# A change to a kernel

A Trainium2 kernel in raw Bass. Each change is traced through the code before it is run; then its result is given, and at the end why.

## The inputs

The reference program's inputs, by name, type and shape:

~~~text
x: float32 [32, 512, 512]
condB_dt: float32 [32]
itok_B_0_15: int32 [32]
L0_cond_A_grid: float32 [2, 512, 512]
L0_cond_B_grid: float32 [3, 512, 512]
L1_cond_down_W: float32 [128, 512]
L1_cond_down_b: float32 [128]
L1_cond_up_W: float32 [512, 128]
L1_cond_up_b: float32 [512]
L1_cond_expert_W: float32 [16, 128, 128]
L1_cond_expert_b: float32 [16, 128]
L1_cond_domain_emb: float32 [16, 128]
L1_cond_ln_gamma: float32 [512]
L1_cond_ln_beta: float32 [512]
~~~

## The kernel

This version passes the check below. Lines that stand in the diff are not repeated here, as marked.

~~~python
import concourse.bass as bass
from concourse import mybir
from contextlib import ExitStack
def stencil_adapter_kernel(nc, x, dt_b, expert_id, A_grid, B_grid, down_W, down_b, up_W, up_b,
                           expert_W, expert_b, domain_emb, ln_gamma, ln_beta, out):
    fp32, i32 = mybir.dt.float32, mybir.dt.int32
    ALU, ACT, AX = mybir.AluOpType, mybir.ActivationFunctionType, mybir.AxisListType
    NB, S, DD = x.shape
    A, E = down_b.shape[0], expert_b.shape[0]
    P = 128
# ... lines 11 to 16 stand in the diff
    V_UPB, V_DOWNB = ROWS, ROWS + CB
    GRAD = (3.0, -3.0, 1.0, 0.0)
    GRAD2 = (4.0, -6.0, 4.0, -1.0)
    EDGE = (-3.0, 4.0, -1.0)
    x_v = x.rearrange("b (p t) d -> b p (t d)", t=T)
    out_v = out.rearrange("b (p t) d -> b p (t d)", t=T)
    grid_v = [g.rearrange("c (p t) d -> c p t d", t=T) for g in (A_grid, B_grid)]
    comb_dram = nc.dram_tensor("comb_dram", [ROWS, P, DD + CB], fp32, kind="Internal").ap()
    ctx = ExitStack()
    with ctx:
        def sb(name, shape, dt=fp32):
            return ctx.enter_context(nc.sbuf_tensor(name, shape, dt))
        def pb(name, shape):
            return ctx.enter_context(nc.psum_tensor(name, shape, fp32))
        def sem(name):
            return ctx.enter_context(nc.semaphore(name))
        c_xp, c_xm, c_yp, c_ym, c_c, c_z = (sb(n, [P, T, DD]) for n in ("c_xp", "c_xm", "c_yp", "c_ym", "c_c", "c_z"))
        c_yghost = sb("c_yghost", [P, 2, T, 4])
# ... lines 35 to 41 stand in the diff
        vecT = sb("vecT", [P, P])
# ... lines 43 to 48 stand in the diff
        U, V, Yp, Ym, C = (sb(n, [P, 2, T, H]) for n in ("U", "V", "Yp", "Ym", "C"))
        Z = sb("Z", [P, T, DD])
        D = sb("D", [P, T, H])
        yg_part = sb("yg_part", [P, 2, T, 4])
        de_part = sb("de_part", [P, 2, T, 3])
        xT = sb("xT", [P, CB, S])
        xbT = sb("xbT", [P, CB, S])
        hT = sb("hT", [A, S])
        comb = sb("comb", [P, 2, DD + CB])
        total = sb("total", [P, 4, 2])
        neg_mean = sb("neg_mean", [P, 4, 2])
        squares = sb("squares", [P, 4, 2])
        spent = sb("spent", [P, 2, DD])
        var = sb("var", [P, 4, 2])
# ... lines 63 to 73 stand in the diff
        upN = U[:, 1, :, :].rearrange("p t h -> p (t h)")[:, 0:DD]
        vec_a = V[:, 0, 0, 0:P]
        vec_b = V[:, 1, 0, 0:P]
        expert = sb("expert", [A, 2, A])
# ... lines 78 to 91 stand in the diff
        comb_stored = [sem(f"comb_stored{k}") for k in range(2)]
        stored = [sem(f"stored{n}") for n in range(4)]
# ... lines 94 to 101 stand in the diff
            with eng.Fori(LEAD // 2, NB // 2 - 1) as i:
                body(i * 2, 0)
                body(i * 2 + 1, 1)
            body(NB - 2, 0), body(NB - 1, 1)
        def pair_of(b, k, h, back):
            q = b * 2 + (h - back)
            return (q, (2 * k + h - back) % 4) if known(q, 0) else None
# ... lines 109 to 127 stand in the diff
                sp.dma_start(expert[:, k, :], expert_W[i * 2 + k]).then_inc(expert_in[k], 16)
            def comb_stores(i, k):
                sp.wait_ge(s["comb_sb_ready"], i * 2 + (k + 1))
                sp.dma_start(comb_dram[i * 2 + k], comb[:, k, :]).then_inc(comb_stored[k], 16)
            for k in range(2):
                expert_loads(0, k)
            with sp.Fori(1, E // 2) as i:
                for k in range(2):
                    expert_loads(i, k)
                    comb_stores(i - 1, k)
            for k in range(2):
                comb_stores(E // 2 - 1, k)
            for k in range(2):
                comb_stores(E // 2, k)
# ... lines 142 to 151 stand in the diff
                src = g[:, n, :, :].rearrange("p a d -> p (a d)")
                sp.dma_start(out_v[bass.ds(b2, 1), :, th * 2 * DD:(th + 1) * 2 * DD].rearrange("a p d -> p (a d)"),
                             src).then_inc(stored[n], 16)
# ... lines 155 to 166 stand in the diff
                            sp.wait_ge(s["out_ready"], (b - back) * 2 + (th + 1))
                            store_pair((b - back, th), (2 * (k - back) + th) % 4)
            all_batches(sp, body)
            for q in range(2 * NB - 5, 2 * NB):
                sp.wait_ge(s["out_ready"], q + 1)
                store_pair((q // 2, q % 2), q % 4)
            for n in range(4):
                sp.wait_ge(stored[n], 16 * (NB // 2))
        @block.gpsimd
        def _(pool):
            pool.memset(wide[:, :], 0.0).then_inc(s["seeded"], 1)
            for tile, value in ((minus_half, -0.5), (one_over_d, 1.0 / DD), (eps, EPS)):
                pool.memset(tile[:, :], value).then_inc(s["seeded"], 1)
# ... lines 180 to 201 stand in the diff
                pool.wait_ge(s["var_done"], q + 1)
                pool.tensor_tensor(out=var_eps[:, n, :], in0=var[:, n, :], in1=eps[:, :], op=ALU.add).then_inc(s["ve_done"], 1)
                pool.wait_ge(s["ve_done"], q + 1)
                pool.tensor_tensor(out=rstd[:, n, :], in0=var_eps[:, n, :], in1=minus_half[:, :], op=ALU.pow).then_inc(s["rstd_ready"], 1)
            def body(b, k):
                for h in range(2):
                    products(b, k, h)
            all_batches(pool, body)
            for q in range(2 * NB - 5, 2 * NB):
                inverse_deviation(q, q % 4)
        @block.scalar
# ... lines 213 to 219 stand in the diff
            act.wait_ge(s["zeroed"], 3)
            act.dma_start(vec_a[0:E, :], expert_b).then_inc(s["vecs_in"], 16)
            act.dma_start(vec_b[0:E, :], domain_emb).then_inc(s["vecs_in"], 16)
            act.dma_start(vec_b[KEEP0:KEEP0 + 1, :], domain_emb[0:1, :]).then_inc(s["vecs_in"], 16)
# ... lines 224 to 253 stand in the diff
                act.activation(comb[:, k, DD:DD + CB], biasT[:, :, bass.ds(i * 2 + k, 1)].rearrange("p c a -> p (c a)"), ACT.Copy)
                act.activation(comb[:, k, 0:DD], src, ACT.Copy).then_inc(s["comb_sb_ready"], 1)
            def comb_row(i, k):
                act.wait_ge(s["comb_ps_ready"], i * 2 + (k + 1))
                comb_out(i, k, y_ps[2 + k][:, :])
            for k in range(2):
                comb_row(0, k)
            with act.Fori(1, E // 2) as i:
                for k in range(2):
                    comb_row(i, k)
            for k in range(2):
                comb_out(E // 2, k, upT[:, :])
            def statistics(q, n):
                if known(q):
                    act.wait_ge(s["squares_done"], q * 2)
                for j in range(2):
                    act.wait_ge(s["y_ready"], q * 2 + (j + 1))
                    act.activation(spent[:, j, :], y_ps[2 * (n % 2) + j][:, :], ACT.Identity,
                                   accum_out=total[:, n, j:j + 1]).then_inc(s["total_done"], 1)
                act.wait_ge(s["total_done"], q * 2 + 2)
                act.activation(neg_mean[:, n, :], total[:, n, :], ACT.Copy, scale=-1.0 / DD).then_inc(s["mean_done"], 1)
                act.wait_ge(s["mean_done"], q + 1)
                for j in range(2):
                    act.activation(spent[:, j, :], y_ps[2 * (n % 2) + j][:, :], ACT.Square, bias=neg_mean[:, n, j:j + 1],
# ... lines 278 to 283 stand in the diff
                    act.wait_ge(s["h_ready"], b + 0)
                    act.wait_ge(s["xb_ready"], b * CB)
                for c in range(CB):
# ... lines 287 to 295 stand in the diff
                act.wait_ge(s["x_taken"], b * CB + CB)
# ... lines 297 to 308 stand in the diff
            pe.wait_ge(s["wide_ready"], 1)
            pe.wait_ge(s["down_in"], 16)
            for c in range(CB):
                last = pe.transpose(x_ps[0][:, c * P:c * P + P], downN[:, c * P:c * P + P], ident)
            last.then_inc(s["weights_t"], 1)
            pe.wait_ge(s["up_in"], 16)
            for c in range(CB):
# ... lines 316 to 322 stand in the diff
                last = pe.matmul(y_ps[0][:, c * P:c * P + ROWS], upT[:, c * P:c * P + P], vecT[:, 0:ROWS], start=True, stop=True)
            last.then_inc(s["bias_ps"], 1)
            def comb_row(i, k):
                pe.wait_ge(expert_in[k], i * 16 + 16)
                if known(i):
                    pe.wait_ge(s["comb_sb_ready"], i * 2 + (k - 1))
                pe.matmul(y_ps[2 + k][:, :], expert[:, k, :], upT[:, :], start=True, stop=True).then_inc(s["comb_ps_ready"], 1)
            for k in range(2):
                comb_row(0, k)
            with pe.Fori(1, E // 2) as i:
                for k in range(2):
                    comb_row(i, k)
            def stencil(b, k, h):
                if h == 0:
                    pe.wait_ge(f_in[k], batch_loads(b, k))
# ... lines 338 to 346 stand in the diff
                    for t in range(T):
                        add(f[:, k, t, cols], t, start=(t == 0))
                    for t in range(T):
                        add(C[:, h, t, loc], t)
                    for t in range(T):
                        add(Yp[:, h, t, loc], t)
                    for t in range(T):
                        add(Ym[:, h, t, loc], t)
                    for t in range(T):
                        add(U[:, h, t, loc], (t - 1) % T, shift_up if t == 0 else None)
                    for t in range(T):
# ... lines 358 to 364 stand in the diff
                for t in (2 * th, 2 * th + 1):
                    if t == 0:
                        pe.wait_ge(s["hid_ready"], b + 1)
                        pe.wait_ge(comb_in[k], batch_combs(b, k))
                        pe.wait_ge(s["xb_ready"], b * CB + CB)
                    if known(b):
                        pe.wait_ge(s["g_done"], (b - 1) * T + (t + 1))
                    pe.matmul(y_ps[t][:, :], hT[:, t * P:t * P + P], comb[:, k, 0:DD], start=True, stop=False, skip_group_check=True)
                    for c in range(CB):
# ... lines 374 to 392 stand in the diff
        @block.vector
        def _(dve):
            dve.memset(vec_a, 0.0).then_inc(s["zeroed"], 1)
# ... lines 396 to 407 stand in the diff
            dve.wait_ge(s["idx_step"], 3)
            dve.tensor_tensor(out=idx_w[:, 3, :], in0=idx_w[:, 0, :], in1=idx_w[:, 1, :], op=ALU.add).then_inc(s["idx_step"], 1)
            dve.wait_ge(s["idx_step"], 4)
# ... lines 411 to 417 stand in the diff
                    r = j if side == 0 else 3 - j
                    col = j if side == 0 else DD - 4 + j
                    sign = 1.0 if side == 0 else -1.0
                    w = c_yghost[:, side, :, j]
                    dve.tensor_scalar(w, c_yp[:, :, col], 0.5 * GRAD2[r], None, ALU.mult).then_inc(s["edge_ready"], 1)
                    n_edge += 1
                    if GRAD[r]:
                        dve.wait_ge(s["edge_ready"], n_edge)
# ... lines 426 to 463 stand in the diff
                                                  op0=ALU.mult, op1=ALU.mult))
                    step(dve.scalar_tensor_tensor(out=rb0[:, r, :], in0=rb0[:, r, :], scalar=w_grad2[:, r:r + 1], in1=rf[:, r, :],
# ... lines 466 to 478 stand in the diff
                    step(dve.tensor_scalar(e, z[:, col:col + 1], -sign * EDGE[0], None, ALU.mult))
                    settle()
                    for jj, wgt in ((j1, EDGE[1]), (j2, EDGE[2])):
# ... lines 482 to 488 stand in the diff
                dve.wait_ge(s["u_ready"], b + 1)
                if known(b):
                    dve.wait_ge(s["x_ready"], (b - 1) * CB + (2 * h + 2))
                z0, z1 = (0, H + 1) if h == 0 else (H + 1, DD)
                dve.tensor_tensor(out=Z[:, :, z0:z1], in0=u[:, k, :, z0:z1], in1=c_z[:, :, z0:z1], op=ALU.mult).then_inc(s["z_done"], 1)
# ... lines 494 to 500 stand in the diff
                else:
                    dve.tensor_tensor(out=D[:, :, 0:H - 1], in0=Z[:, :, H + 1:DD], in1=Z[:, :, H - 1:DD - 2], op=ALU.subtract).then_inc(s["d_done"], 1)
                dve.wait_ge(s["edge_parts"], n + 1)
# ... lines 504 to 515 stand in the diff
                for j in range(2):
                    dve.wait_ge(s["squares_done"], q * 2 + (j + 1))
                    dve.scalar_tensor_tensor(out=g[:, n, j, :], in0=y_ps[2 * (n % 2) + j][:, :], scalar=neg_mean[:, n, j:j + 1],
                                             in1=gamma[:, :], op0=ALU.add, op1=ALU.mult).then_inc(s["g_done"], 1)
            def finish(q, n):
                dve.wait_ge(s["rstd_ready"], q + 1)
                dve.wait_ge(s["g_done"], q * 2 + 2)
                for j in range(2):
                    last = dve.scalar_tensor_tensor(out=g[:, n, j, :], in0=g[:, n, j, :], scalar=rstd[:, n, j:j + 1], in1=beta[:, :],
                                                    op0=ALU.mult, op1=ALU.add)
                last.then_inc(s["out_ready"], 1)
            def norm_slot(b, k, h):
                for back, what in ((4, centre), (5, finish)):
                    q = pair_of(b, k, h, back)
                    if q:
                        what(*q)
            def body(b, k):
                for h in range(2):
                    row_terms(b, k, h)
                    if isinstance(b, int) and (b, h) == (0, 0):
# ... lines 536 to 541 stand in the diff
                if q < 2 * NB:
                    centre(q, q % 4)
                finish(q - 1, (q - 1) % 4)
_INS = ['x', 'condB_dt', 'itok_B_0_15', 'L0_cond_A_grid', 'L0_cond_B_grid', 'L1_cond_down_W', 'L1_cond_down_b',
        'L1_cond_up_W', 'L1_cond_up_b', 'L1_cond_expert_W', 'L1_cond_expert_b', 'L1_cond_domain_emb',
        'L1_cond_ln_gamma', 'L1_cond_ln_beta']
def kernel(**inputs):
    import numpy as _np
    import concourse.bacc as _bacc
    from concourse import mybir as _mybir
    from concourse.bass_utils import run_bass_kernel_spmd as _run
    nc = _bacc.Bacc("TRN2", target_bir_lowering=False, num_devices=1)
    arrays, args = {}, []
    for name in _INS:
        a = _np.ascontiguousarray(inputs[name])
        arrays[f"in_{name}_dram"] = a
        args.append(nc.dram_tensor(f"in_{name}_dram", a.shape, _mybir.dt.from_np(a.dtype), kind="ExternalInput").ap())
    args.append(nc.dram_tensor("out_0_dram", inputs["x"].shape, _mybir.dt.float32, kind="ExternalOutput").ap())
    stencil_adapter_kernel(nc, *args)
    r = _run(nc, [arrays], core_ids=[0])
    return r.results[0]["out_0_dram"]
~~~

## The check

Each version is built for the chip and then run in the instruction-level simulator with its race detector on. The run must end, and the outputs must be finite and agree with the reference within bounds. A version can fail by a data race, a semaphore race, a deadlock, NaN or inf, wrong values, a read of memory that it has not written, or a refusal by the build. The simulator fills memory that was never written with NaN and refuses most reads of bytes that still belong to an earlier tile.

## Change 1, to the kernel above

~~~diff
--- before.py
+++ after.py
@@ -11,6 +11,7 @@
     T = S // P
     CB = DD // P
     H = DD // 2
+    EDGE_OPS = 20
     LEAD = 4
     EPS = 1e-5
     KEEP0, KEEPN, ROWS = E, E + 1, E + 2
@@ -35,7 +36,7 @@
         c_dedge = sb("c_dedge", [P, 2, T, 3])
         wide = sb("wide", [P, P + 4])
         ident, shift_up, shift_down = wide[:, 2:P + 2], wide[:, 3:P + 3], wide[:, 1:P + 1]
-        dts = sb("dts", [P, NB])
+        dts = sb("dts", [P, 2])
         gamma, beta = sb("gamma", [P, DD]), sb("beta", [P, DD])
         downT = sb("downT", [P, CB, A])
         upT = sb("upT", [A, DD])
@@ -43,6 +44,7 @@
         biasT = sb("biasT", [P, CB, ROWS])
         rows = sb("rows", [1, NB], i32)
         ghosts = sb("ghosts", [P, DD])
+        picks = sb("picks", [P, 2 * NB])
         minus_half, one_over_d, eps = (sb(n, [P, 2]) for n in ("minus_half", "one_over_d", "eps"))
         f = sb("f", [P, 2, T, DD])
         u = sb("u", [P, 2, T, DD])
@@ -63,11 +65,10 @@
         var_eps = sb("var_eps", [P, 4, 2])
         rstd = sb("rstd", [P, 4, 2])
         g = sb("g", [P, 4, 2, DD])
-        rf = sb("rf", [2 * NB, T, DD])
-        rb2 = sb("rb2", [2 * NB, T, DD])
-        ra0, rb0 = xT[0:2 * NB, :, :], xbT[0:2 * NB, :, :]
-        w_grad, w_grad2, w_z = (sb(n, [2 * NB, 4]) for n in ("w_grad", "w_grad2", "w_z"))
-        dt2 = sb("dt2", [2 * NB, 1])
+        rf, rb2 = (sb(n, [P, 2, DD]) for n in ("rf", "rb2"))
+        ra0, rb0 = xT[:, 0:2, :], xbT[:, 0:2, :]
+        w_grad, w_grad2, w_z = (sb(n, [P, 2]) for n in ("w_grad", "w_grad2", "w_z"))
+        dt2 = sb("dt2", [P, 1])
         halfX, halfY = g[:, 0:2, :, :], g[:, 2:4, :, :]
         flat = lambda v: v.rearrange("p a b d -> p (a b d)")
         downN = U[:, 0, :, :].rearrange("p t h -> p (t h)")[:, 0:DD]
@@ -78,14 +79,15 @@
         idx_i = sb("idx_i", [1, NB], i32)
         idx_w = sb("idx_w", [1, 4, NB])
         x_ps = [pb(f"x_ps{n}", [P, S]) for n in range(2)]
-        h_ps = pb("h_ps", [A, S])
+        u_ps = pb("u_ps", [P, T, H])
         y_ps = [pb(f"y_ps{n}", [P, DD]) for n in range(T)]
-        names = ("grid_in small_in border_in vecs_in zeroed seeded wide_ready down_in up_in "
-                 "half_ready coef_ready edge_ready weights_t weights_ready vec_sum vec_t vec_ready bias_ps bias_ready "
+        names = ("small_in border_in vecs_in zeroed seeded wide_ready down_in up_in "
+                 "half_ready sum_ready c_ready z_ready coef_ready edge_ready weights_t weights_ready vec_sum vec_t vec_ready bias_ps bias_ready "
                  "comb_ps_ready comb_sb_ready border_step ghosts_ready idx_step rows_ready "
-                 "u_ready z_done d_done xp_done edge_parts edges_done xm_done uv_done y_done "
+                 "picks_ready u_ready u_ps_ready z_done d_done xp_done edge_parts edges_done xm_done uv_done y_done "
                  "x_ready x_taken xb_ready h_ready hid_ready y_ready total_done mean_done squares_done g_done var_done ve_done rstd_ready out_ready")
         s = {n: sem(n) for n in names.split()}
+        grid_in = {n: sem(f"grid_in_{n}") for n in ("A0", "B0", "A1", "B1", "B2")}
         f_in = [sem(f"f_in{k}") for k in range(2)]
         comb_in = [sem(f"comb_in{k}") for k in range(2)]
         expert_in = [sem(f"expert_in{k}") for k in range(2)]
@@ -94,8 +96,9 @@
         def known(n, least=1):
             return not isinstance(n, int) or n >= least
         def batch_loads(b, k):
+            return (b - k) * 16 + 32
+        def batch_combs(b, k):
             return (b - k) * 8 + 16
-        batch_combs = batch_loads
         def all_batches(eng, body):
             for b in range(LEAD):
                 body(b, b % 2)
@@ -109,19 +112,24 @@
         block = ctx.enter_context(nc.Block())
         @block.sync
         def _(sp):
-            sp.dma_start(c_ym[:, :, :], grid_v[0][1]).then_inc(s["grid_in"], 16)
-            sp.dma_start(c_yp[:, :, :], grid_v[1][1]).then_inc(s["grid_in"], 16)
-            sp.dma_start(c_xp[:, :, :], grid_v[1][0]).then_inc(s["grid_in"], 16)
-            sp.dma_start(c_xm[:, :, :], grid_v[0][0]).then_inc(s["grid_in"], 16)
-            sp.dma_start(c_z[:, :, :], grid_v[1][2]).then_inc(s["grid_in"], 16)
+            sp.dma_start(c_xp[:, :, :], grid_v[1][0]).then_inc(grid_in["B0"], 16)
+            sp.dma_start(c_xm[:, :, :], grid_v[0][0]).then_inc(grid_in["A0"], 16)
+            sp.dma_start(c_yp[:, :, :], grid_v[1][1]).then_inc(grid_in["B1"], 16)
+            sp.dma_start(c_ym[:, :, :], grid_v[0][1]).then_inc(grid_in["A1"], 16)
             sp.dma_start(f[:, 0, :, :], x_v[0]).then_inc(f_in[0], 16)
+            sp.dma_start(dts[:, 0:1], dt_b[0:1].partition_broadcast(P)).then_inc(f_in[0], 16)
+            sp.dma_start(c_z[:, :, :], grid_v[1][2]).then_inc(grid_in["B2"], 16)
+            for m in range(2):
+                for side in range(2):
+                    r0 = 2 * m + (0, S - 4)[side]
+                    p0 = 2 * NB * m + NB * side
+                    p1 = p0 + NB
+                    sp.dma_start(rf[p0:p1, :, :], x[:, r0:r0 + 2, :]).then_inc(s["border_in"], 16)
+                    sp.dma_start(dt2[p0:p1, :], dt_b.rearrange("(b a) -> b a", a=1)).then_inc(s["border_in"], 16)
+                    for dst, src in ((ra0[p0:p1], A_grid[0]), (rb0[p0:p1], B_grid[0]), (rb2[p0:p1, :, :], B_grid[2])):
+                        sp.dma_start(dst, src[r0:r0 + 2, :].partition_broadcast(NB)).then_inc(s["border_in"], 16)
             sp.dma_start(f[:, 1, :, :], x_v[1]).then_inc(f_in[1], 16)
-            for side, r0 in ((0, 0), (1, S - 4)):
-                p0, p1 = side * NB, (side + 1) * NB
-                sp.dma_start(rf[p0:p1, :, :], x[:, r0:r0 + 4, :]).then_inc(s["border_in"], 16)
-                sp.dma_start(dt2[p0:p1, :], dt_b.rearrange("(b a) -> b a", a=1)).then_inc(s["border_in"], 16)
-                for dst, src in ((ra0[p0:p1], A_grid[0]), (rb0[p0:p1], B_grid[0]), (rb2[p0:p1, :, :], B_grid[2])):
-                    sp.dma_start(dst, src[r0:r0 + 4, :].partition_broadcast(NB)).then_inc(s["border_in"], 16)
+            sp.dma_start(dts[:, 1:2], dt_b[1:2].partition_broadcast(P)).then_inc(f_in[1], 16)
             def expert_loads(i, k):
                 if known(i):
                     sp.wait_ge(s["comb_ps_ready"], i * 2 + (k - 1))
@@ -142,10 +150,11 @@
             for k in range(2):
                 sp.wait_ge(comb_stored[k], 16 * (E // 2 + 1))
             sp.wait_ge(s["rows_ready"], 1)
-            def load_comb(b, k):
-                e = sp.value_load(rows[0:1, bass.ds(b, 1)], min_val=0, max_val=ROWS - 1)
+            def table_row(b):
+                return sp.value_load(rows[0:1, bass.ds(b, 1)], min_val=0, max_val=ROWS - 1)
+            def load_comb(e, k):
                 sp.dma_start(comb[:, k, :], comb_dram[bass.ds(e, 1), :, :].rearrange("a p d -> p (a d)")).then_inc(comb_in[k], 16)
-            load_comb(0, 0)
+            load_comb(table_row(0), 0)
             def store_pair(q, slot):
                 b2, th = q
                 n = slot
@@ -155,12 +164,15 @@
             def body(b, k):
                 last = isinstance(b, int) and b == NB - 1
                 if not last:
+                    e = table_row(b + 1)
                     if known(b):
+                        following = b + 1 if isinstance(b, int) else sp.snap(b + 1)
                         sp.wait_ge(s["x_ready"], b * CB)
-                        sp.dma_start(f[:, 1 - k, :, :], x_v[bass.ds(b + 1, 1), :, :].rearrange("a p d -> p (a d)")
+                        sp.dma_start(f[:, 1 - k, :, :], x_v[bass.ds(following, 1), :, :].rearrange("a p d -> p (a d)")
                                      ).then_inc(f_in[1 - k], 16)
+                        sp.dma_start(dts[:, 1 - k:2 - k], dt_b[bass.ds(following, 1)].partition_broadcast(P)).then_inc(f_in[1 - k], 16)
                         sp.wait_ge(s["y_ready"], b * T)
-                    load_comb(b + 1, 1 - k)
+                    load_comb(e, 1 - k)
                 if known(b, 2):
                     for back, th in ((3, 1), (2, 0)):
                         if known(b, back):
@@ -180,22 +192,27 @@
             pool.wait_ge(s["seeded"], 1)
             pool.affine_select(out=wide[:, :], in_=wide[:, :], compare_op=ALU.not_equal, fill=1.0,
                                base=2, pattern=[[-1, P + 4]], channel_multiplier=1).then_inc(s["wide_ready"], 1)
-            pool.wait_ge(s["coef_ready"], 6)
-            pool.wait_ge(s["vec_t"], 1)
+            pool.wait_ge(s["half_ready"], 2)
+            pool.tensor_tensor(out=c_c[:, :, :], in0=halfX.rearrange("p a b d -> p (a b) d"), in1=halfY.rearrange("p a b d -> p (a b) d"),
+                               op=ALU.add).then_inc(s["sum_ready"], 1)
+            pool.wait_ge(s["coef_ready"], 4)
             def products(b, k, h):
                 J = slice(H * h, H * h + H)
                 pool.wait_ge(s["u_ready"], b + 1)
                 if known(b):
                     pool.wait_ge(s["x_ready"], (b - 1) * CB + (2 * h + 2))
-                pool.tensor_tensor(out=V[:, h, :, :], in0=u[:, k, :, J], in1=c_xm[:, :, J], op=ALU.mult).then_inc(s["xm_done"], 1)
+                a, lo, n = (1, 0, H - 1) if h == 0 else (0, H - 1, H)
+                pool.tensor_tensor(out=Ym[:, h, :, a:a + n], in0=u[:, k, :, lo:lo + n], in1=c_ym[:, :, lo:lo + n], op=ALU.mult)
                 q = pair_of(b, k, h, 5)
                 if q:
                     inverse_deviation(*q)
-                a, lo, n = (1, 0, H - 1) if h == 0 else (0, H - 1, H)
-                pool.tensor_tensor(out=Ym[:, h, :, a:a + n], in0=u[:, k, :, lo:lo + n], in1=c_ym[:, :, lo:lo + n], op=ALU.mult)
                 lo, n = (1, H) if h == 0 else (H + 1, H - 1)
-                pool.tensor_tensor(out=Yp[:, h, :, 0:n], in0=u[:, k, :, lo:lo + n], in1=c_yp[:, :, lo:lo + n], op=ALU.mult)
-                pool.tensor_tensor(out=C[:, h, :, :], in0=u[:, k, :, J], in1=c_c[:, :, J], op=ALU.mult).then_inc(s["y_done"], 1)
+                last = pool.tensor_tensor(out=Yp[:, h, :, 0:n], in0=u[:, k, :, lo:lo + n], in1=c_yp[:, :, lo:lo + n], op=ALU.mult)
+                if h == 0:
+                    if isinstance(b, int) and b == 0:
+                        pool.wait_ge(s["c_ready"], 1)
+                    last = pool.tensor_tensor(out=C[:, h, :, :], in0=u[:, k, :, J], in1=c_c[:, :, J], op=ALU.mult)
+                last.then_inc(s["y_done"], 1)
             def inverse_deviation(q, n):
                 pool.wait_ge(s["squares_done"], q * 2 + 2)
                 pool.tensor_tensor(out=var[:, n, :], in0=squares[:, n, :], in1=one_over_d[:, :], op=ALU.mult).then_inc(s["var_done"], 1)
@@ -213,7 +230,6 @@
         def _(act):
             act.dma_start(downN, down_W).then_inc(s["down_in"], 16)
             act.dma_start(upN.rearrange("p (c a) -> p c a", c=CB), up_W.rearrange("(c p) a -> p c a", p=P)).then_inc(s["up_in"], 16)
-            act.dma_start(dts[:, :], dt_b.partition_broadcast(P)).then_inc(s["small_in"], 16)
             act.dma_start(idx_i[:, :], expert_id.rearrange("(a b) -> a b", a=1)).then_inc(s["small_in"], 16)
             act.dma_start(gamma[:, :], ln_gamma.partition_broadcast(P)).then_inc(s["small_in"], 16)
             act.dma_start(beta[:, :], ln_beta.partition_broadcast(P)).then_inc(s["small_in"], 16)
@@ -224,30 +240,40 @@
             act.dma_start(vec_b[KEEPN:KEEPN + 1, :], domain_emb[E - 1:E, :]).then_inc(s["vecs_in"], 16)
             act.dma_start(vec_b[V_UPB:V_UPB + CB, :], up_b.rearrange("(c p) -> c p", p=P)).then_inc(s["vecs_in"], 16)
             act.dma_start(vec_b[V_DOWNB:V_DOWNB + 1, :], down_b.rearrange("(a p) -> a p", a=1)).then_inc(s["vecs_in"], 16)
-            act.wait_ge(s["grid_in"], 80)
+            act.wait_ge(grid_in["B0"], 16)
+            act.activation(flat(halfX), c_xp[:, :, :].rearrange("p t d -> p (t d)"), ACT.Copy, scale=0.5).then_inc(s["half_ready"], 1)
+            act.wait_ge(grid_in["B1"], 16)
             act.activation(flat(halfY), c_yp[:, :, :].rearrange("p t d -> p (t d)"), ACT.Copy, scale=0.5).then_inc(s["half_ready"], 1)
-            act.activation(flat(halfX), c_xp[:, :, :].rearrange("p t d -> p (t d)"), ACT.Copy, scale=0.5).then_inc(s["half_ready"], 1)
             def scale_by_dt(b, k):
                 act.wait_ge(f_in[k], batch_loads(b, k))
                 if known(b, 2):
                     act.wait_ge(s["uv_done"], (b - 1) * 2)
                     act.wait_ge(s["y_done"], (b - 1) * 2)
                 act.activation(u[:, k, :, :].rearrange("p t d -> p (t d)"), f[:, k, :, :].rearrange("p t d -> p (t d)"),
-                               ACT.Copy, scale=dts[:, bass.ds(b, 1)]).then_inc(s["u_ready"], 1)
+                               ACT.Copy, scale=dts[:, k:k + 1]).then_inc(s["u_ready"], 1)
+            def scale_half(b, k, h):
+                if known(b) or h:
+                    act.wait_ge(s["uv_done"], b * 2 + h)
+                act.activation(u_ps[:, :, :], f[:, k, :, H * h:H * h + H], ACT.Copy,
+                               scale=dts[:, k:k + 1]).then_inc(s["u_ps_ready"], 1)
+            scale_by_dt(0, 0)
+            scale_half(0, 0, 0)
+            act.wait_ge(s["edge_ready"], EDGE_OPS)
+            act.activation(c_z[:, :, :].rearrange("p t d -> p (t d)"), c_z[:, :, :].rearrange("p t d -> p (t d)"), ACT.Copy, scale=0.25).then_inc(s["z_ready"], 1)
+            act.wait_ge(s["sum_ready"], 1)
+            act.activation(c_c[:, :, :].rearrange("p t d -> p (t d)"), c_c[:, :, :].rearrange("p t d -> p (t d)"), ACT.Copy, scale=-2.0).then_inc(s["c_ready"], 1)
             act.wait_ge(s["weights_t"], 1)
             act.activation(downT[:, :, :].rearrange("p c a -> p (c a)"), x_ps[0][:, :], ACT.Copy).then_inc(s["weights_ready"], 1)
             act.wait_ge(s["weights_t"], 2)
             act.activation(upT[:, :], x_ps[1][:, :], ACT.Copy).then_inc(s["weights_ready"], 1)
             act.wait_ge(s["vec_t"], 1)
-            act.activation(vecT[:, :], h_ps[:, 0:P], ACT.Copy).then_inc(s["vec_ready"], 1)
+            act.activation(vecT[:, :], y_ps[1][:, 0:P], ACT.Copy).then_inc(s["vec_ready"], 1)
             act.wait_ge(s["vec_ready"], 1)
             act.wait_ge(s["bias_ps"], 1)
             for c in range(CB):
                 act.activation(biasT[:, c, :], y_ps[0][:, c * P:c * P + ROWS], ACT.Identity,
                                bias=vecT[:, V_UPB + c:V_UPB + c + 1]).then_inc(s["bias_ready"], 1)
             act.wait_ge(s["bias_ready"], CB)
-            act.wait_ge(s["small_in"], 64)
-            scale_by_dt(0, 0)
             def comb_out(i, k, src):
                 if known(i):
                     act.wait_ge(comb_stored[k], i * 16)
@@ -278,6 +304,9 @@
                                    accum_out=squares[:, n, j:j + 1]).then_inc(s["squares_done"], 1)
             def body(b, k):
                 last = isinstance(b, int) and b == NB - 1
+                scale_half(b, k, 1)
+                if known(b, 2):
+                    statistics((b - 2) * 2 + 1, (2 * k + 1) % 4)
                 if not last:
                     scale_by_dt(b + 1, 1 - k)
                 if known(b):
@@ -287,9 +316,12 @@
                     act.wait_ge(s["x_ready"], b * CB + (c + 1))
                     if isinstance(b, int) and b == 0 and c == 0:
                         act.wait_ge(s["ghosts_ready"], 1)
-                    act.activation(xT[:, c, :], x_ps[c % 2][:, :], ACT.Relu).then_inc(s["x_taken"], 1)
-                    if c == 1 and known(b):
-                        statistics((b - 1) * 2, (2 * (k - 1)) % 4)
+                    act.activation(xT[:, c, :], x_ps[(c + k) % 2][:, :], ACT.Relu).then_inc(s["x_taken"], 1)
+                    if c == 1:
+                        if known(b):
+                            statistics((b - 1) * 2, (2 * (k - 1)) % 4)
+                        if not last:
+                            scale_half(b + 1, 1 - k, 0)
                 act.wait_ge(comb_in[k], batch_combs(b, k))
                 if known(b):
                     act.wait_ge(s["y_ready"], b * T)
@@ -297,12 +329,10 @@
                 for c in range(CB):
                     act.activation(xbT[:, c, :], xT[:, c, :], ACT.Identity,
                                    bias=comb[:, k, DD + c:DD + c + 1]).then_inc(s["xb_ready"], 1)
-                if known(b):
-                    statistics((b - 1) * 2 + 1, (2 * (k - 1) + 1) % 4)
                 act.wait_ge(s["h_ready"], b + 1)
-                act.activation(hT[:, :], h_ps[:, :], ACT.Gelu, bias=vecT[:, V_DOWNB:V_DOWNB + 1]).then_inc(s["hid_ready"], 1)
+                act.activation(hT[:, :], x_ps[(CB + k) % 2][:, :], ACT.Gelu, bias=vecT[:, V_DOWNB:V_DOWNB + 1]).then_inc(s["hid_ready"], 1)
             all_batches(act, body)
-            for q in range(2 * NB - 2, 2 * NB):
+            for q in range(2 * NB - 3, 2 * NB):
                 statistics(q, q % 4)
         @block.tensor
         def _(pe):
@@ -316,7 +346,7 @@
                 last = pe.transpose(x_ps[1][:, c * P:c * P + P], upN[:, c * P:c * P + P], ident)
             last.then_inc(s["weights_t"], 1)
             pe.wait_ge(s["vec_sum"], 1)
-            pe.transpose(h_ps[:, 0:P], vec_a, ident).then_inc(s["vec_t"], 1)
+            pe.transpose(y_ps[1][:, 0:P], vec_a, ident).then_inc(s["vec_t"], 1)
             pe.wait_ge(s["weights_ready"], 2)
             pe.wait_ge(s["vec_ready"], 1)
             for c in range(CB):
@@ -338,9 +368,11 @@
                 pe.wait_ge(s["y_done"], b * 2 + (h + 1))
                 pe.wait_ge(s["uv_done"], b * 2 + (h + 1))
                 for c in (2 * h, 2 * h + 1):
-                    if known(b) or c >= 2:
+                    if c >= 2:
                         pe.wait_ge(s["x_taken"], b * CB + (c - 1))
-                    bank, cols, loc = x_ps[c % 2], slice(c * P, c * P + P), slice((c % 2) * P, (c % 2) * P + P)
+                    elif known(b):
+                        pe.wait_ge(*((s["x_taken"], b * CB), (s["hid_ready"], b + 0))[c])
+                    bank, cols, loc = x_ps[(c + k) % 2], slice(c * P, c * P + P), slice((c % 2) * P, (c % 2) * P + P)
                     def add(term, t_out, shift=None, start=False):
                         pe.matmul(bank[:, t_out * P:t_out * P + P], term, ident if shift is None else shift, start=start, stop=False,
                                   is_transpose=(shift is None), skip_group_check=True)
@@ -358,7 +390,7 @@
                         add(V[:, h, t, loc], (t + 1) % T, shift_down if t == T - 1 else None)
                     if isinstance(b, int) and b == 0 and c == 0:
                         pe.wait_ge(s["ghosts_ready"], 1)
-                    pick = wide[:, 2:P + 2].rearrange("p (s b) -> p b s", b=NB)[:, bass.ds(b, 1), 0:2].rearrange("p a s -> p (a s)")
+                    pick = picks[:, :].rearrange("p (s b) -> p b s", b=NB)[:, bass.ds(b, 1), :].rearrange("p a s -> p (a s)")
                     pe.matmul(bank[:, 0:S:S - 1], ghosts[:, cols], pick, start=False, stop=True,
                               skip_group_check=True).then_inc(s["x_ready"], 1)
             def up(b, k, th):
@@ -374,19 +406,17 @@
                         last = pe.matmul(y_ps[t][:, c * P:c * P + P], xbT[:, c, t * P:t * P + P], ident, start=False,
                                          stop=(c == CB - 1), is_transpose=True, skip_group_check=True)
                     last.then_inc(s["y_ready"], 1)
-            def down(b):
+            def down(b, k):
                 pe.wait_ge(s["x_taken"], b * CB + CB)
-                if known(b):
-                    pe.wait_ge(s["hid_ready"], b + 0)
                 for c in range(CB):
-                    last = pe.matmul(h_ps[:, :], downT[:, c, :], xT[:, c, :], start=(c == 0), stop=(c == CB - 1))
+                    last = pe.matmul(x_ps[(CB + k) % 2][:, :], downT[:, c, :], xT[:, c, :], start=(c == 0), stop=(c == CB - 1))
                 last.then_inc(s["h_ready"], 1)
             def body(b, k):
                 for h in range(2):
                     stencil(b, k, h)
                     if known(b):
                         up(b - 1, 1 - k, h)
-                down(b)
+                down(b, k)
             all_batches(pe, body)
             for th in range(2):
                 up(NB - 1, 1, th)
@@ -396,12 +426,15 @@
             dve.memset(vec_b, 0.0).then_inc(s["zeroed"], 1)
             dve.memset(ghosts[:, :], 0.0).then_inc(s["zeroed"], 1)
             for r in range(4):
+                p0, col = 2 * NB * (r // 2), slice(r % 2, r % 2 + 1)
                 for w, first, last, scale in ((w_grad, GRAD[r], -GRAD[3 - r], 0.5), (w_grad2, GRAD2[r], GRAD2[3 - r], 0.5),
                                               (w_z, GRAD[r], -GRAD[3 - r], 0.25)):
-                    dve.memset(w[0:NB, r:r + 1], first * scale)
-                    dve.memset(w[NB:2 * NB, r:r + 1], last * scale).then_inc(s["border_step"], 1)
+                    dve.memset(w[p0:p0 + NB, col], first * scale)
+                    dve.memset(w[p0 + NB:p0 + 2 * NB, col], last * scale).then_inc(s["border_step"], 1)
             n_border = [12]
-            dve.wait_ge(s["small_in"], 64)
+            dve.wait_ge(s["wide_ready"], 1)
+            dve.tensor_tensor(out=picks[:, :], in0=ident[:, 0:2 * NB], in1=ident[:, 2 * NB:4 * NB], op=ALU.add).then_inc(s["picks_ready"], 1)
+            dve.wait_ge(s["small_in"], 48)
             dve.tensor_scalar(idx_w[:, 0, :], idx_i[:, :], 0.0, float(E - 1), ALU.max, ALU.min).then_inc(s["idx_step"], 1)
             dve.tensor_scalar(idx_w[:, 1, :], idx_i[:, :], 0.0, float(KEEP0), ALU.is_lt, ALU.mult).then_inc(s["idx_step"], 1)
             dve.tensor_scalar(idx_w[:, 2, :], idx_i[:, :], float(E - 1), float(KEEPN - (E - 1)), ALU.is_gt, ALU.mult).then_inc(s["idx_step"], 1)
@@ -411,7 +444,18 @@
             dve.tensor_tensor(out=rows[:, :], in0=idx_w[:, 3, :], in1=idx_w[:, 2, :], op=ALU.add).then_inc(s["rows_ready"], 1)
             dve.wait_ge(s["vecs_in"], 96)
             dve.tensor_tensor(out=vec_a, in0=vec_a, in1=vec_b, op=ALU.add).then_inc(s["vec_sum"], 1)
-            dve.wait_ge(s["grid_in"], 80)
+            def grids(plus, minus, half, n):
+                hv = half.rearrange("p a b d -> p (a b) d")
+                dve.wait_ge(s["half_ready"], n + 1)
+                dve.scalar_tensor_tensor(out=plus[:, :, :], in0=minus[:, :, :], scalar=-0.5, in1=hv,
+                                         op0=ALU.mult, op1=ALU.add).then_inc(s["coef_ready"], 1)
+                dve.wait_ge(s["coef_ready"], 1 + 2 * n)
+                dve.scalar_tensor_tensor(out=minus[:, :, :], in0=minus[:, :, :], scalar=0.5, in1=hv,
+                                         op0=ALU.mult, op1=ALU.add).then_inc(s["coef_ready"], 1)
+            dve.wait_ge(grid_in["A0"], 16)
+            grids(c_xp, c_xm, halfX, 0)
+            dve.wait_ge(grid_in["A1"], 16)
+            dve.wait_ge(grid_in["B1"], 16)
             n_edge = 0
             for side in range(2):
                 for j in range(4):
@@ -426,38 +470,31 @@
                         dve.scalar_tensor_tensor(out=w, in0=c_ym[:, :, col], scalar=0.5 * sign * GRAD[r], in1=w,
                                                  op0=ALU.mult, op1=ALU.add).then_inc(s["edge_ready"], 1)
                         n_edge += 1
+            dve.wait_ge(s["edge_ready"], n_edge)
+            grids(c_yp, c_ym, halfY, 1)
+            dve.wait_ge(grid_in["B2"], 16)
+            for side in range(2):
                 for j in range(3):
                     r = j if side == 0 else 2 - j
                     col = j if side == 0 else DD - 3 + j
                     sign = 1.0 if side == 0 else -1.0
                     dve.tensor_scalar(c_dedge[:, side, :, j], c_z[:, :, col], 0.25 * sign * EDGE[r], None, ALU.mult).then_inc(s["edge_ready"], 1)
                     n_edge += 1
-            dve.wait_ge(s["edge_ready"], n_edge)
-            dve.scalar_tensor_tensor(out=c_c[:, :, :], in0=c_xp[:, :, :], scalar=-1.0, in1=c_yp[:, :, :],
-                                     op0=ALU.mult, op1=ALU.subtract).then_inc(s["coef_ready"], 1)
-            dve.tensor_scalar(c_z[:, :, :], c_z[:, :, :], 0.25, None, ALU.mult).then_inc(s["coef_ready"], 1)
-            dve.wait_ge(s["coef_ready"], 2)
-            for n, (plus, minus, half) in enumerate(((c_yp, c_ym, halfY), (c_xp, c_xm, halfX))):
-                dve.wait_ge(s["half_ready"], n + 1)
-                hv = half.rearrange("p a b d -> p (a b) d")
-                dve.scalar_tensor_tensor(out=plus[:, :, :], in0=minus[:, :, :], scalar=-0.5, in1=hv,
-                                         op0=ALU.mult, op1=ALU.add).then_inc(s["coef_ready"], 1)
-                dve.wait_ge(s["coef_ready"], 3 + 2 * n)
-                dve.scalar_tensor_tensor(out=minus[:, :, :], in0=minus[:, :, :], scalar=0.5, in1=hv,
-                                         op0=ALU.mult, op1=ALU.add).then_inc(s["coef_ready"], 1)
-            dve.wait_ge(s["coef_ready"], 6)
+            assert n_edge == EDGE_OPS
+            dve.wait_ge(s["edge_ready"], EDGE_OPS)
+            dve.wait_ge(s["coef_ready"], 4)
+            dve.wait_ge(s["z_ready"], 1)
             def row_ghosts():
-                R = 2 * NB
                 def step(ins):
                     ins.then_inc(s["border_step"], 1)
                     n_border[0] += 1
                 def settle():
                     dve.wait_ge(s["border_step"], n_border[0])
-                dve.wait_ge(s["border_in"], 160)
+                dve.wait_ge(s["border_in"], 20 * 16)
                 settle()
                 step(dve.tensor_scalar(rf[:, :, :], rf[:, :, :], dt2[:, :], None, ALU.mult))
                 settle()
-                for r in range(4):
+                for r in range(2):
                     step(dve.scalar_tensor_tensor(out=rb2[:, r, :], in0=rb2[:, r, :], scalar=w_z[:, r:r + 1], in1=rf[:, r, :],
                                                   op0=ALU.mult, op1=ALU.mult))
                     step(dve.scalar_tensor_tensor(out=ra0[:, r, :], in0=ra0[:, r, :], scalar=w_grad[:, r:r + 1], in1=rf[:, r, :],
@@ -466,13 +503,10 @@
                                                   op0=ALU.mult, op1=ALU.mult))
                 settle()
                 step(dve.tensor_tensor(out=ra0[:, :, :], in0=ra0[:, :, :], in1=rb0[:, :, :], op=ALU.add))
-                step(dve.tensor_tensor(out=rb2[:, 0:2, :], in0=rb2[:, 0:2, :], in1=rb2[:, 2:4, :], op=ALU.add))
-                settle()
-                step(dve.tensor_tensor(out=ra0[:, 0:2, :], in0=ra0[:, 0:2, :], in1=ra0[:, 2:4, :], op=ALU.add))
                 step(dve.tensor_tensor(out=rb2[:, 0, :], in0=rb2[:, 0, :], in1=rb2[:, 1, :], op=ALU.add))
                 settle()
                 step(dve.tensor_tensor(out=ra0[:, 0, :], in0=ra0[:, 0, :], in1=ra0[:, 1, :], op=ALU.add))
-                z, d = rb2[:, 0, :], rb2[:, 2, :]
+                z, d = rb2[:, 0, :], rb2[:, 1, :]
                 step(dve.tensor_tensor(out=d[:, 1:DD - 1], in0=z[:, 0:DD - 2], in1=z[:, 2:DD], op=ALU.subtract))
                 for col, j1, j2, sign in ((0, 1, 2, 1.0), (DD - 1, DD - 2, DD - 3, -1.0)):
                     e = d[:, col:col + 1]
@@ -482,7 +516,7 @@
                         step(dve.scalar_tensor_tensor(out=e, in0=z[:, jj:jj + 1], scalar=-sign * wgt, in1=e, op0=ALU.mult, op1=ALU.add))
                         settle()
                 dve.wait_ge(s["zeroed"], 3)
-                dve.tensor_tensor(out=ghosts[0:R, :], in0=ra0[:, 0, :], in1=d, op=ALU.add).then_inc(s["ghosts_ready"], 1)
+                dve.tensor_tensor(out=ghosts[:, :], in0=ra0[:, 0, :], in1=d, op=ALU.add).then_inc(s["ghosts_ready"], 1)
             def row_terms(b, k, h):
                 n = b * 2 + h
                 J = slice(H * h, H * h + H)
@@ -494,7 +528,6 @@
                 e4, e3 = ((0, 4), (0, 3)) if h == 0 else ((DD - 4, DD), (DD - 3, DD))
                 dve.tensor_tensor(out=yg_part[:, h, :, :], in0=u[:, k, :, e4[0]:e4[1]], in1=c_yghost[:, h, :, :], op=ALU.mult)
                 dve.tensor_tensor(out=de_part[:, h, :, :], in0=u[:, k, :, e3[0]:e3[1]], in1=c_dedge[:, h, :, :], op=ALU.mult).then_inc(s["edge_parts"], 1)
-                dve.tensor_tensor(out=U[:, h, :, :], in0=u[:, k, :, J], in1=c_xp[:, :, J], op=ALU.mult).then_inc(s["xp_done"], 1)
                 dve.wait_ge(s["z_done"], n + 1)
                 if h == 0:
                     dve.tensor_tensor(out=D[:, :, 1:H], in0=Z[:, :, 2:H + 1], in1=Z[:, :, 0:H - 1], op=ALU.subtract).then_inc(s["d_done"], 1)
@@ -504,12 +537,19 @@
                 ghost, edge = (Ym[:, h, :, 0:1], D[:, :, 0:1]) if h == 0 else (Yp[:, h, :, H - 1:H], D[:, :, H - 1:H])
                 dve.tensor_reduce(ghost, yg_part[:, h, :, :], AX.X, ALU.add)
                 dve.tensor_reduce(edge, de_part[:, h, :, :], AX.X, ALU.add).then_inc(s["edges_done"], 1)
+                dve.wait_ge(s["u_ps_ready"], n + 1)
+                if h == 1:
+                    if isinstance(b, int) and b == 0:
+                        dve.wait_ge(s["c_ready"], 1)
+                    dve.tensor_tensor(out=C[:, h, :, :], in0=u_ps[:, :, :], in1=c_c[:, :, J], op=ALU.mult)
+                dve.tensor_tensor(out=U[:, h, :, :], in0=u_ps[:, :, :], in1=c_xp[:, :, J], op=ALU.mult).then_inc(s["xp_done"], 1)
+                dve.tensor_tensor(out=u_ps[:, :, :], in0=u_ps[:, :, :], in1=c_xm[:, :, J], op=ALU.mult).then_inc(s["xm_done"], 1)
                 dve.wait_ge(s["d_done"], n + 1)
+                dve.wait_ge(s["edges_done"], n + 1)
                 dve.wait_ge(s["xp_done"], n + 1)
-                dve.wait_ge(s["edges_done"], n + 1)
                 dve.tensor_tensor(out=U[:, h, :, :], in0=U[:, h, :, :], in1=D[:, :, :], op=ALU.add)
                 dve.wait_ge(s["xm_done"], n + 1)
-                dve.tensor_tensor(out=V[:, h, :, :], in0=V[:, h, :, :], in1=D[:, :, :], op=ALU.subtract).then_inc(s["uv_done"], 1)
+                dve.tensor_tensor(out=V[:, h, :, :], in0=u_ps[:, :, :], in1=D[:, :, :], op=ALU.subtract).then_inc(s["uv_done"], 1)
             def centre(q, n):
                 if known(q, 4):
                     dve.wait_ge(stored[n], (q - n) * 4)
@@ -536,6 +576,7 @@
                         row_ghosts()
                     norm_slot(b, k, h)
             dve.wait_ge(s["weights_t"], 2)
+            dve.wait_ge(s["vec_t"], 1)
             all_batches(dve, body)
             for m in range(5):
                 q = 2 * NB - 4 + m
~~~

### Trace

**1. Hunks in order.**
- Constant: `EDGE_OPS = 20`.
- SBUF: `dts` shrinks to [P, 2]; `picks` [P, 2*NB] is new; `rf, rb2, ra0, rb0`, the weights and `dt2` now cover P partitions with 2 rows.
- PSUM: `h_ps` goes, `u_ps` [P, T, H] arrives.
- Semaphores: five `grid_in`, plus `sum_ready`, `c_ready`, `z_ready`, `picks_ready`, `u_ps_ready`.
- Counts: `batch_loads` becomes `(b-k)*16+32`; `batch_combs` keeps 8 per batch.
- SP: loads are reordered, dt is loaded per batch, and there are 20 border loads.
- Pool: makes the `c_c` sum, drops the V product, and keeps only half 0 of C.
- ACT: adds `scale_half`, scales `c_z` and `c_c`, and moves the odd statistics.
- PE: bank `(c+k)%2`; `down` goes into `x_ps[(CB+k)%2]`; `picks` is the moving operand.
- DVE: builds `picks`, runs `grids`, and forms C for half 1, U and V from `u_ps`.

**2. Shapes and space.** `ghosts[:, :]` is written from 4*NB border partitions, and `ident[:, 2*NB:4*NB]` pairs with a 2*NB slice, so the layout uses P = 4*NB = 128 and NB = 32. T = 4 and `y_ps` has T banks. With DD = S = 512, H = 256, so `u_ps` is 4*256*4 = 4096 bytes, two banks. The total is 2 + 2 + 4 = 8 banks of 2 KiB, exactly full. `rf` and `rb2` halve in SBUF, so there is no growth concern.

**3. Load counts.** f and dt each add 16 to `f_in[k]`. Batch 0 needs 32, batch 2 needs 64, batch 31 (k=1) needs 30*16+32 = 512 = 16 batches * 32. Could a later DMA fill the count? The next load on the same k follows `sp.wait_ge(s["x_ready"], b * CB)`, after the older batch was consumed. That wait also protects `f` and the `dts` column: PE's `x_ready` follows `uv_done`, which follows `u_ps_ready`. `small_in` now has three DMAs, and 48 matches. `border_in` is 2*2*5 = 20 DMAs, matching `20 * 16`.

**4. Border arithmetic.** Partition starts are 0, 32, 64 and 96. For r = 3, `p0 = 64` and column 1; the side-0 load there starts at row 2, so column 1 is row 3. Side 1 starts at S-4+2m, again local row r. `picks` column s*32+b has ones at partitions s*32+b and 64+s*32+b, so the matmul adds both row halves. The derivative is linear, so summing after it is equivalent. `d = rb2[:, 1, :]` overwrites a row just read, but `settle()` lies between. The memsets still raise `border_step` by 12.

**5. Does PE see `picks`?** Nobody waits on `picks_ready`. PE waits `ghosts_ready` before its first use, and that increment is on a later DVE instruction. The Trainium skill describes the VectorE queue as strict FIFO, with a held-up start after each op, so the earlier write is complete by then.

**6. Coefficients.** `c_c` is -2*(0.5*Bx+0.5*By), the old value. Pool waits `half_ready` 2, ACT waits `sum_ready`, and both C writers wait `c_ready` in batch 0. `grids` n=0 waits half 1 and n=1 waits half 2; ACT makes X first, then Y. The internal wait is 1, then 3, and the total is 4. Edge ops: 2*(4+3) + 2*3 = 20, so the assertion holds. ACT scales `c_z` after edge 20, which already follows the B2 wait; DVE then waits `z_ready`. The half buffers in `g` are not overwritten until `centre(0)`, long after `c_ready`.

**7. Startup aliases.** V holds `vec_a`; DVE now writes V first and waits `vec_t` 1. U holds the weights, and `weights_t` 2 remains. The transposed vector in `y_ps[1]` is read by ACT before `vec_ready`, which PE awaits. Pool no longer touches V, so its dropped `vec_t` wait is not needed.

**8. `u_ps` life.** Writes are (0,0), (0,1), (1,0) and so on. Each waits `uv_done` b*2+h, the V subtraction that last reads the previous contents. For batch 1 half 0 that is 2; for a middle batch 10 half 1 it is 21. DVE waits `u_ps_ready` n+1, then forms C, U, and `u_ps` in place. Operands are legal: one PSUM input with one SBUF input, fp32 writes. U+D waits `xp_done`, and V waits `xm_done`, so read-after-write is closed.

**9. In-place overwrite.** Question: the U product reads `u_ps` and the next DVE instruction overwrites it with no wait. Is this a race? Both run on one in-order queue, and the skill says the next op does not start until the pipe empties unless it is not held. The documented hazard is a stale read after a write, whereas here an earlier stream reads and a later stream writes the same addresses in the same order. The later writes trail the earlier reads. Whether the detector demands a semaphore for this same-engine order is not stated, so some risk stays.

**10. PSUM banks of `x_ps`.** Batch k=0 uses banks 0,1,0,1 and down bank 0. Batch k=1 uses 1,0,1,0 and down bank 1. After batch 0, c=0 goes to bank 1 and waits `x_taken` 4. c=1 goes to bank 0 and waits `hid_ready` 1, the Gelu read. c=2 and c=3 wait b*4+1 and b*4+2. `down` waits all four takes. No two engines meet in a bank here.

**11. Cycles.** ACT body b first waits `uv_done` 2b+1, needing only DVE row_terms(b,0), whose `u_ps` half came from body b-1. Statistics 2b-3 then needs `y_ready` 4(b-1), from PE body b-1. DVE slot (b,1) does `centre(2b-3)` after that; PE up(b-1,1) needs this centre, and ACT waits `y_ready` 4b only later. At c=1, statistics 2b-2 needs up(b-1,0), which needs `centre(2b-4)` in slot (b,0), whose statistics ran in body b-1. `scale_half(b+1,0)` needs `uv_done` 2b+2, which depends on nothing later in ACT. Slot number: (2b-3)%4 = (2k+1)%4. The tail runs 2NB-3 to 2NB-1, following 2NB-5 and 2NB-4 in the last body. No cycle appears.

**12. C and u reuse.** C half 1 now comes from DVE before `uv_done`; half 0 comes from Pool under `y_done`; PE waits both. Overwrites wait `x_ready` (b-1)*4+2h+2. `u[1-k]` waits both done counts of batch b-1. `table_row` still follows `rows_ready`.

**13. Weighing.** Counts, banks, aliases and waits agree. The riskiest new access is the in-place `u_ps` product after the U product, ordered by the DVE queue alone; its later RAW is closed by `dve.wait_ge(s["xm_done"], n + 1)`, and its refill by `act.wait_ge(s["uv_done"], b * 2 + h)`. The forecast is a pass, with a data race as the main alternative.

Verdict before the run: it passes the check (chance of passing: 69 in 100).

### Result

The version passed the check.

## Why change 1 passed

A near version failed with a data race:

~~~text
RaceCondition: Single-core race (core 0)
WRITE(V) without proper synchronization with prior op READ(V) which is PE instruction #9, but this WRITE is only synchronized with PE instructions through #8.
Prior Instruction I-1175 :  PE Matmult wait:S[vec_sum]>=1 out=[dt.float32@y_ps1_set:[[512, 128], [1, 128]]] in=[dt.float32@wide_set+2:[[132, 128], [1, 128]], dt.float32@V_set:[[2048, 128], [1, 128]]] start_tensor_calc=True stop_tensor_calc=True is_transpose=True tile_size=(128, 128) tile_position=(0, 0)  update:S[vec_t]++1
[cut]
~~~

From that version to this one:

~~~diff
--- before.py
+++ after.py
@@ -197,5 +197,4 @@
                                op=ALU.add).then_inc(s["sum_ready"], 1)
             pool.wait_ge(s["coef_ready"], 4)
-            pool.wait_ge(s["vec_t"], 1)
             def products(b, k, h):
                 J = slice(H * h, H * h + H)
@@ -578,4 +577,5 @@
                     norm_slot(b, k, h)
             dve.wait_ge(s["weights_t"], 2)
+            dve.wait_ge(s["vec_t"], 1)
             all_batches(dve, body)
             for m in range(5):
~~~

The easiest place to break was `V`, whose storage also holds `vec_a`. PE reads it in `pe.transpose(y_ps[1][:, 0:P], vec_a, ident)`. Before the change Pool wrote `V` first, behind its own `pool.wait_ge(s["vec_t"], 1)`. Now DVE writes `V` first, in `dve.tensor_tensor(out=V[:, h, :, :], in0=u_ps[:, :, :], ...)`, so DVE must be ordered after that read, and here the wait stands on DVE.

`dve.wait_ge(s["weights_t"], 2)` is not enough. With CB = 4 the two transpose loops are PE instructions 1 to 8, and the `vec_a` transpose is the ninth. The near version kept the wait on Pool, and its message says exactly this: the write to V is synchronized with PE only through #8, while the read is #9, waiting on `vec_sum` and raising `vec_t`. The DVE waits before its first V write do not help: ACT raises `u_ready` 1, `u_ps_ready` 1 and `z_ready` before it waits on `vec_t`.

The added `dve.wait_ge(s["vec_t"], 1)` covers #9, and Pool no longer writes V. The rule, from the message, is that a write must be ordered after an earlier read on another engine. It agrees with the skill's account of engines that run in parallel and meet only through semaphores. The chip itself was not run.

The trace in hindsight. Step 7 decided it: it saw that DVE now writes V first and cited the `vec_t` wait, though step 13 ranked `u_ps` as riskier.

Step 5, "with a held-up start after each op, so the earlier write is complete by then", is false as a reading of the skill: an op that is not held starts earlier, and the DRAIN is not a data-visibility fence.

Step 8, "Each waits `uv_done`", is false for (0,0): `if known(b) or h` skips the wait there, and no earlier `u_ps` contents exist.

The result settles two doubts for the checker only: it accepts the in-place `u_ps` product of step 9, and the unawaited `picks_ready` of step 5.

To carry over. When the first write to an aliased buffer moves to another engine, check that the wait for the old contents' last reader moves with it, counting which of that reader's instructions each remaining wait covers.
